# A change to a kernel

A Trainium2 kernel in raw Bass. Each change is traced through the code before it is run; then its result is given, and at the end why.

## The inputs

From the reference program:

~~~python
kernel_name = 'mk_flamingo_gated_d1_seqx_r8_929d22'
~~~

The reference program's inputs, by name, type and shape:

~~~text
x: float32 [8, 128, 128]
ctx_1024: float32 [8, 128, 128]
g_xattn: float32 [1]
g_ffn: float32 [1]
L0_xattn_Wk: float32 [128, 128]
L0_xattn_Wv: float32 [128, 128]
L0_xattn_bv: float32 [128]
L0_xattn_Wq: float32 [128, 128]
L0_xattn_bq: float32 [128]
L0_xattn_Wo: float32 [128, 128]
L0_xattn_bo: float32 [128]
L0_ffn_router_w: float32 [128, 16]
L0_ffn_expert_bias: float32 [16]
L0_ffn_shared_w1: float32 [1, 128, 512]
L0_ffn_shared_w2: float32 [1, 128, 512]
L0_ffn_shared_w3: float32 [1, 512, 128]
L0_ffn_routed_w1: float32 [16, 128, 128]
L0_ffn_routed_w2: float32 [16, 128, 128]
L0_ffn_routed_w3: float32 [16, 128, 128]
~~~

## The kernel

This version passes the check below. Parts that the changes do not touch are left out, as marked.

~~~python
from contextlib import ExitStack
import concourse.bass as bass
from concourse import mybir
F32 = mybir.dt.float32
BF16 = mybir.dt.bfloat16
I32 = mybir.dt.int32
U32 = mybir.dt.uint32
ALU = mybir.AluOpType
ACT = mybir.ActivationFunctionType
AX = mybir.AxisListType.X
P = 128
def flamingo_block(
    nc: bass.Bass,
    x: bass.AP,
    ctx_in: bass.AP,
    attn_params: bass.AP,
    row_params: bass.AP,
    shared_w: bass.AP,
    routed_w: bass.AP,
    out: bass.AP,
):
    B, S, D = x.shape
    E = routed_w.shape[0]
    H = shared_w.shape[1] // 3
    HJ = H // P
    HALF = B // 2
    SCALE = float(D) ** -0.5
    EPS = 1e-5
    TOP = 2
    DENSE = 2
    RARE = B * (E - DENSE)
    GROUP = 2
    GROUPS = RARE // GROUP
    W_RING = 16
    FIRST_DENSE = 2 * HJ
    BEFORE_LIST = FIRST_DENSE + DENSE
    CHUNKS = BEFORE_LIST + DENSE
    HID_RING = 4
    PV_BANK = (6, 2, 3, 7)
    assert S == P and D == P and HALF * P == 512 and B * E == P and RARE % GROUP == 0
    with ExitStack() as stack:
        def sb(name, shape, dt=F32):
            return stack.enter_context(nc.sbuf_tensor(name, shape, dt))
        def sem(name):
            return stack.enter_context(nc.semaphore(name))
        bank = [stack.enter_context(nc.psum_tensor(f"bank{i}", [P, 512], F32)) for i in range(8)]
# ... lines 47 to 55 left out
        ident = sb("ident", [P, P])
# ... lines 57 to 62 left out
        earlier_pair = sb("earlier_pair", [P, P], BF16)
        slot_index = sb("slot_index", [P, RARE])
        pair_int = sb("pair_int", [P, 1], I32)
        pair_f = sb("pair_f", [P, 1])
        pair_expert_int = sb("pair_expert_int", [P, 1], I32)
        pair_expert = sb("pair_expert", [P, 1])
        pair_ids = sb("pair_ids", [P, 4], BF16)
# ... lines 70 to 73 left out
        tanh_g = sb("tanh_g", [P, 2])
# ... lines 75 to 95 left out
        scores = sb("scores", [P, B, E])
# ... lines 97 to 100 left out
        chosen = sb("chosen", [P, B, E], BF16)
        gates = sb("gates", [P, 1 + B * E])
        pair_gates = gates[:, 1:1 + B * E].rearrange("p (b e) -> p b e", b=B)
        counts = sb("counts", [P, 1 + E])
# ... lines 105 to 110 left out
        is_dense = sb("is_dense", [P, 1])
        listed = sb("listed", [P, 1])
        rank = sb("rank", [P, 1])
        place = sb("place", [P, RARE + 1], BF16)
        tile_list = sb("tile_list", [4, RARE + 1], I32)
        silu_t = sb("silu_t", [P, 2, 512])
        hid = sb("hid", [P, HID_RING, 512])
        acc = sb("acc", [P, B * D])
        dense_w = sb("dense_w", [P, DENSE, 3 * P])
        tile_w = sb("tile_w", [P, W_RING, 3 * P])
        tile_silu = sb("tile_silu", [P, 2, P])
        tile_hid = sb("tile_hid", [P, 3, P])
# ... lines 123 to 129 left out
        stored = sem("stored")
# ... lines 131 to 133 left out
        route_consts_ready = sem("route_consts_ready")
# ... lines 135 to 174 left out
        route_step = sem("route_step")
        chosen_ready = sem("chosen_ready")
        counts_done = sem("counts_done")
        dense_index_ready = sem("dense_index_ready")
        listed_ready = sem("listed_ready")
        rank_done = sem("rank_done")
        place_ready = sem("place_ready")
        list_done = sem("list_done")
        list_ready = sem("list_ready")
        up_done = sem("up_done")
        silu_ready = sem("silu_ready")
        hid_ready = sem("hid_ready")
        down_done = sem("down_done")
        acc_ready = sem("acc_ready")
        dense_added = sem("dense_added")
        r_up_done = sem("r_up_done")
        r_silu_ready = sem("r_silu_ready")
        r_hid_ready = sem("r_hid_ready")
        r_down_done = sem("r_down_done")
        rare_added = sem("rare_added")
# ... lines 195 to 197 left out
        o_dram = out.rearrange("b s d -> s b d")
        acc_blocks = acc[:, :].rearrange("p (b d) -> p b d", b=B)
        def halves(h):
            return slice(h * HALF, (h + 1) * HALF)
        def twos(p):
            return slice(2 * p, 2 * p + 2)
        def half_of(k):
            return (0 if k < BEFORE_LIST else 1) if k >= FIRST_DENSE else k // HJ
        def dense_of(k):
            return (k - FIRST_DENSE) % DENSE
        def up_weights(k):
            if k < FIRST_DENSE:
                j = k % HJ
                return shared_sb[:, j * P:(j + 1) * P], shared_sb[:, H + j * P:H + (j + 1) * P]
            return dense_w[:, dense_of(k), 0:P], dense_w[:, dense_of(k), P:2 * P]
        def down_weights(k):
            if k < FIRST_DENSE:
                j = k % HJ
                return shared_sb[:, 2 * H + j * P:2 * H + (j + 1) * P]
            return dense_w[:, dense_of(k), 2 * P:3 * P]
        def down_bank(k, b):
            if k < FIRST_DENSE:
                return bank[half_of(k)]
            if k == CHUNKS - 1 and b >= 2:
                return bank[0]
            return bank[2 + dense_of(k)]
        @block.sync
        def _(sp):
            for h in range(2):
                sp.dma_start(x_sb[:, halves(h), :], x_dram[:, halves(h), :]).then_inc(x_loaded[h], 16)
            sp.dma_start(ctx_sb[:, halves(1), :], c_dram[:, halves(1), :]).then_inc(ctx_loaded[1], 16)
            sp.dma_start(shared_sb[:, :], shared_w).then_inc(shared_loaded, 16)
            sp.wait_ge(dense_index_ready, 1)
            for i in range(DENSE):
                e = sp.value_load(dense_index[0:1, i:i + 1], min_val=0, max_val=E - 1)
                sp.dma_start(dense_w[:, i, :], routed_w[bass.ds(e, 1), :, :].rearrange("e p f -> (e p) f"))\
                  .then_inc(dense_w_loaded[i], 16)
            def load_weights(t):
                if t >= W_RING:
                    sp.wait_ge(r_down_done, t - W_RING + 1)
                e = sp.value_load(tile_list[0:1, t:t + 1], min_val=0, max_val=E - 1)
                sp.dma_start(tile_w[:, t % W_RING, :], routed_w[bass.ds(e, 1), :, :].rearrange("e p f -> (e p) f"))\
                  .then_inc(tile_w_loaded[t % W_RING], 16)
            def more_groups(g):
                if g < GROUPS:
                    with sp.If(count > GROUP * g):
                        for t in range(GROUP * g, GROUP * (g + 1)):
                            load_weights(t)
                        more_groups(g + 1)
                    with sp.Else():
                        sp.wait_ge(rare_added, GROUP * g)
                else:
                    sp.wait_ge(rare_added, RARE)
            sp.wait_ge(list_ready, 1)
            count = sp.value_load(tile_list[3:4, RARE:RARE + 1], min_val=0, max_val=RARE)
            more_groups(0)
            sp.wait_ge(dense_added, DENSE * HALF)
            sp.dma_start(o_dram[:, halves(0), :], acc_blocks[:, halves(0), :]).then_inc(stored, 16)
            for q in (2, 3):
                sp.wait_ge(dense_added, (2 * DENSE - 1) * HALF + 2 * (q - 1))
                sp.dma_start(o_dram[:, twos(q), :], acc_blocks[:, twos(q), :]).then_inc(stored, 16)
            sp.wait_ge(stored, 16 * 3)
        @block.gpsimd
        def _(pool):
            pool.memset(ident[:, :], 0.0).then_inc(zeroed, 1)
            pool.wait_ge(zeroed, 1)
            pool.affine_select(out=ident[:, :], in_=ident[:, :], compare_op=ALU.not_equal, fill=1.0,
                               base=0, pattern=[[-1, P]], channel_multiplier=1).then_inc(ident_ready, 1)
            pool.memset(neg_half[:, :], -0.5).then_inc(consts_ready, 1)
            pool.memset(ones_mat[:, :], 1.0).then_inc(consts_ready, 1)
            pool.memset(ones_row[:, :], 1.0).then_inc(consts_ready, 1)
            def inverse_deviation(n, h):
                pool.wait_ge(var_ready, 2 * n + h + 1)
                pool.tensor_tensor(rstd[:, n, halves(h)], var_eps[:, n, halves(h)], neg_half[:, :], ALU.pow)\
                    .then_inc(rstd_ready, 1)
            pool.wait_ge(consts_ready, 3)
            inverse_deviation(0, 0)
            inverse_deviation(0, 1)
            pool.memset(ones_bf[:, :], 1.0).then_inc(route_consts_ready, 1)
            pool.memset(gates[:, 0:1], 0.0).then_inc(route_consts_ready, 1)
            pool.memset(pair_ids[:, 3:4], 1.0).then_inc(route_consts_ready, 1)
            pool.iota(expert_index[:, :], pattern=[[1, E]], base=0, channel_multiplier=0,
                      allow_small_or_imprecise_dtypes=True).then_inc(route_consts_ready, 1)
            pool.iota(slot_index[:, :], pattern=[[1, RARE]], base=0, channel_multiplier=0,
                      allow_small_or_imprecise_dtypes=True).then_inc(route_consts_ready, 1)
            pool.iota(pair_int[:, :], pattern=[[0, 1]], base=0, channel_multiplier=1).then_inc(route_consts_ready, 1)
            pool.iota(pair_f[:, :], pattern=[[0, 1]], base=0, channel_multiplier=1,
                      allow_small_or_imprecise_dtypes=True).then_inc(route_consts_ready, 1)
            pool.memset(earlier_pair[:, :], 1.0).then_inc(zeroed, 1)
            pool.wait_ge(zeroed, 2)
            pool.affine_select(out=earlier_pair[:, :], in_=earlier_pair[:, :], compare_op=ALU.is_gt, fill=0.0,
                               base=0, pattern=[[1, P]], channel_multiplier=-1).then_inc(route_consts_ready, 1)
            pool.wait_ge(last_part_ready, 2)
            pool.wait_ge(x_loaded[1], 16)
            pool.tensor_tensor(x2[:, B - 2:B, :], last_part[:, :, :], x_sb[:, B - 2:B, :], ALU.add).then_inc(last_x2_ready, 1)
            inverse_deviation(1, 0)
            inverse_deviation(1, 1)
        @block.scalar
        def _(act):
# ... lines 297 to 350 left out
            def share(k):
                act.wait_ge(up_done, k + 1)
                if k >= 2:
                    act.wait_ge(hid_ready, k - 1)
                nc.scalar.activation(silu_t[:, k % 2, :], bank[4 + 2 * (k % 2)][:, :], ACT.Silu).then_inc(silu_ready, 1)
            for k in range(BEFORE_LIST):
                share(k)
            def rare_silu(t):
                act.wait_ge(r_up_done, t + 1)
                if t >= 2:
                    act.wait_ge(r_hid_ready, t - 1)
                nc.scalar.activation(tile_silu[:, t % 2, :], bank[4 + t % 4][:, 0:P], ACT.Silu).then_inc(r_silu_ready, 1)
            def more_groups(g):
                if g < GROUPS:
                    with act.If(count > GROUP * g):
                        for t in range(GROUP * g, GROUP * (g + 1)):
                            rare_silu(t)
                        more_groups(g + 1)
                    with act.Else():
                        act.wait_ge(r_hid_ready, GROUP * g)
            act.wait_ge(list_ready, 1)
            count = act.value_load(tile_list[3:4, RARE:RARE + 1], min_val=0, max_val=RARE)
            more_groups(0)
            for k in range(BEFORE_LIST, CHUNKS):
                share(k)
        @block.vector
        def _(dve):
            def moments(n, src, h):
                for b in range(HALF):
                    k = HALF * h + b
                    nc.vector.bn_stats(stats[:, n, k, :], src[:, k, :]).then_inc(stats_ready, 1)
                for b in range(HALF):
                    k = HALF * h + b
                    dve.wait_ge(stats_ready, B * n + k + 1)
                    nc.vector.bn_aggr(mean_var[:, n, k, :], stats[:, n, k, :]).then_inc(moments_ready, 1)
                dve.wait_ge(moments_ready, B * n + HALF * (h + 1))
                nc.vector.tensor_scalar(var_eps[:, n, halves(h)], mean_var[:, n, halves(h), 1], EPS, None, ALU.add)\
                    .then_inc(var_ready, 1)
            def normalise(n, src, dst, blocks, ready):
                for k in blocks:
                    nc.vector.tensor_scalar(dst[:, k, :], src[:, k, :], mean_var[:, n, k, 0:1], rstd[:, n, k:k + 1],
                                            ALU.subtract, ALU.mult).then_inc(ready, 1)
            steps = [0]
            def step(ins):
                ins.then_inc(route_step, 1)
                steps[0] += 1
                dve.wait_ge(route_step, steps[0])
# ... lines 398 to 408 left out
            dve.wait_ge(route_consts_ready, 8)
            step(nc.vector.tensor_scalar(pair_expert_int[:, :], pair_int[:, :], E - 1, None, ALU.bitwise_and))
            step(nc.vector.tensor_copy(pair_expert[:, :], pair_expert_int[:, :]))
            nc.vector.tensor_copy(pair_ids[:, 0:1], pair_expert[:, :]).then_inc(route_step, 1)
            nc.vector.tensor_scalar(pair_ids[:, 1:2], pair_f[:, :], pair_expert[:, 0:1], float(S // E), ALU.subtract, ALU.mult)\
                .then_inc(route_step, 1)
            nc.vector.tensor_scalar(pair_ids[:, 2:3], pair_f[:, :], 1.0, None, ALU.add).then_inc(route_step, 1)
            steps[0] += 3
# ... lines 417 to 449 left out
            def share(k):
                dve.wait_ge(silu_ready, k + 1)
                if k >= HID_RING:
                    dve.wait_ge(down_done, k - HID_RING + 1)
                nc.vector.tensor_tensor(hid[:, k % HID_RING, :], silu_t[:, k % 2, :], bank[5 + 2 * (k % 2)][:, :], ALU.mult)\
                    .then_inc(hid_ready, 1)
            def add_residual(h):
                dve.wait_ge(down_done, HJ * (h + 1))
                nc.vector.scalar_tensor_tensor(acc_blocks[:, halves(h), :], bank[h][:, :].rearrange("p (b s) -> p b s", b=HALF),
                                               tanh_g[:, 1:2], x2[:, halves(h), :], ALU.mult, ALU.add).then_inc(acc_ready, 1)
            def add_dense(k, done):
                h, i = half_of(k), dense_of(k)
                dve.wait_ge(acc_ready, h + 1)
                if done:
                    dve.wait_ge(dense_added, done)
                for b in range(HALF):
                    if b == 0:
                        dve.wait_ge(down_done, k + 1)
                    if k == CHUNKS - 1 and b == 2:
                        dve.wait_ge(down_done, k + 2)
                    c = HALF * h + b
                    nc.vector.scalar_tensor_tensor(acc_blocks[:, c, :], down_bank(k, b)[:, b * D:(b + 1) * D],
                                                   dense_gates[:, i, c:c + 1], acc_blocks[:, c, :], ALU.mult, ALU.add)\
                        .then_inc(dense_added, 1)
# ... lines 474 to 487 left out
            step(last)
            nc.vector.tensor_tensor(chosen[:, :, :], onehot[:, 0, :, :], onehot[:, 1, :, :], ALU.add).then_inc(chosen_ready, 1)
            dve.wait_ge(chosen_ready, 1)
            step(nc.vector.scalar_tensor_tensor(pair_gates, scores[:, :, :], tanh_g[:, 1:2], chosen[:, :, :], ALU.mult, ALU.mult))
# ... lines 492 to 501 left out
            step(nc.vector.scalar_tensor_tensor(listed[:, :], is_dense[:, :], 2.0 * B * S, counts[:, 0:1], ALU.mult, ALU.is_lt))
            nc.vector.tensor_copy(place[:, RARE:RARE + 1], listed[:, :]).then_inc(listed_ready, 1)
# ... lines 504 to 509 left out
            nc.vector.tensor_scalar(place[:, 0:RARE], slot_index[:, :], rank[:, 0:1], listed[:, 0:1], ALU.is_equal, ALU.mult)\
                .then_inc(place_ready, 1)
            share(5)
            for i in range(DENSE):
# ... lines 514 to 517 left out
            share(6)
            dve.wait_ge(list_done, 1)
            nc.vector.tensor_copy(tile_list[:, :], bank[3][0:4, 128:128 + RARE + 1]).then_inc(list_ready, 1)
            share(7)
            share(8)
            add_residual(1)
            share(9)
            add_dense(8, 0)
            add_dense(9, HALF)
            def rare_hid(t):
                dve.wait_ge(r_silu_ready, t + 1)
                if t >= 3:
                    dve.wait_ge(r_down_done, t - 2)
                nc.vector.tensor_tensor(tile_hid[:, t % 3, :], tile_silu[:, t % 2, :], bank[4 + t % 4][:, P:2 * P], ALU.mult)\
                    .then_inc(r_hid_ready, 1)
            def add_rare(t):
                to = dve.value_load(tile_list[1:2, t:t + 1], min_val=0, max_val=(B - 1) * S)
                gate = dve.value_load(tile_list[2:3, t:t + 1], min_val=0, max_val=B * E)
                dve.wait_ge(r_down_done, t + 1)
                if t == 0:
                    dve.wait_ge(dense_added, DENSE * HALF)
                    dve.wait_ge(acc_ready, 2)
                else:
                    dve.wait_ge(rare_added, t)
                nc.vector.scalar_tensor_tensor(acc[:, bass.ds(to, D)], bank[t % 2][:, 0:D], gates[:, bass.ds(gate, 1)],
                                               acc[:, bass.ds(to, D)], ALU.mult, ALU.add).then_inc(rare_added, 1)
            def more_groups(g):
                if g < GROUPS:
                    with dve.If(count > GROUP * g):
                        for t in range(GROUP * g, GROUP * (g + 1)):
                            rare_hid(t)
                            if t >= 2:
                                add_rare(t - 2)
                        more_groups(g + 1)
                    with dve.Else():
                        if g:
                            add_rare(GROUP * g - 2)
                            add_rare(GROUP * g - 1)
                        dve.wait_ge(rare_added, GROUP * g)
                else:
                    add_rare(RARE - 2)
                    add_rare(RARE - 1)
                    dve.wait_ge(rare_added, RARE)
            count = dve.value_load(tile_list[3:4, RARE:RARE + 1], min_val=0, max_val=RARE)
            more_groups(0)
            share(10)
            share(11)
            add_dense(10, 0)
            add_dense(11, 3 * HALF)
        @block.tensor
        def _(pe):
            def keep_warm(n, spare=7):
                for _ in range(n):
                    nc.tensor.transpose(bank[spare][:, 0:P], ident[:, :], ident[:, :])
# ... lines 572 to 579 left out
            def turn(dst, src, h, done):
                for b in range(HALF):
                    last = nc.tensor.transpose(dst[:, b * P:(b + 1) * P], src[:, HALF * h + b, :], ident[:, :])
                last.then_inc(done, 1)
# ... lines 584 to 586 left out
            def turn_xn(h):
                pe.wait_ge(xn_ready, HALF * (h + 1))
                turn(bank[4 + h], xn, h, xn_turned)
# ... lines 590 to 639 left out
            def turn_x2n(h):
                pe.wait_ge(x2n_by_dve, 2 * (h + 1))
                pe.wait_ge(x2n_by_act, 2 * (h + 1))
                turn(bank[h], x2n, h, x2n_turned)
# ... lines 644 to 648 left out
            def share_up(k):
                if k >= 2:
                    pe.wait_ge(hid_ready, k - 1)
                h = half_of(k)
                pe.wait_ge(x2nT_ready, h + 1)
                if k >= FIRST_DENSE:
                    pe.wait_ge(dense_w_loaded[dense_of(k)], 16)
                w1, w2 = up_weights(k)
                xt = x2nT[:, h * 512:(h + 1) * 512]
                nc.tensor.matmul(bank[4 + 2 * (k % 2)][:, :], w1, xt, start=True, stop=True)
                nc.tensor.matmul(bank[5 + 2 * (k % 2)][:, :], w2, xt, start=True, stop=True).then_inc(up_done, 1)
            def share_down(k):
                pe.wait_ge(hid_ready, k + 1)
                if k == FIRST_DENSE:
                    pe.wait_ge(list_ready, 1)
                if k >= BEFORE_LIST:
                    pe.wait_ge(dense_added, HALF * (k - FIRST_DENSE - 1))
                first = k >= FIRST_DENSE or k % HJ == 0
                final = k >= FIRST_DENSE or k % HJ == HJ - 1
                for b in range(HALF):
                    opens = first and (b == 0 or (k == CHUNKS - 1 and b == 2))
                    last = nc.tensor.matmul(down_bank(k, b)[:, b * P:(b + 1) * P], hid[:, k % HID_RING, b * P:(b + 1) * P], down_weights(k),
                                            start=opens, stop=final, skip_group_check=True)
                    if b == HALF - 1 or (k == CHUNKS - 1 and b == 1):
                        last.then_inc(down_done, 1)
# ... lines 674 to 686 left out
            pe.wait_ge(route_consts_ready, 8)
# ... lines 688 to 691 left out
            share_up(4)
            share_down(3)
            share_up(5)
            share_down(4)
            pe.wait_ge(listed_ready, 1)
            nc.tensor.matmul(bank[3][:, 32:33], earlier_pair[:, :], place[:, RARE:RARE + 1], start=True, stop=True).then_inc(rank_done, 1)
            share_up(6)
            share_down(5)
            pe.wait_ge(place_ready, 1)
            nc.tensor.matmul(bank[3][0:4, 128:128 + RARE + 1], pair_ids[:, :], place[:, :], start=True, stop=True).then_inc(list_done, 1)
# ... lines 702 to 705 left out
            share_up(9)
            share_down(8)
            share_down(9)
            def rare_up(t):
                off = pe.value_load(tile_list[1:2, t:t + 1], min_val=0, max_val=(B - 1) * S)
                pe.wait_ge(tile_w_loaded[t % W_RING], 16 * (t // W_RING + 1))
                if t >= 4:
                    pe.wait_ge(r_hid_ready, t - 3)
                elif t % 2 == 0:
                    pe.wait_ge(hid_ready, FIRST_DENSE + 1 + t // 2)
                xt = x2nT[:, bass.ds(off, S)]
                dst = bank[4 + t % 4]
                nc.tensor.matmul(dst[:, 0:P], tile_w[:, t % W_RING, 0:P], xt, start=True, stop=True)
                nc.tensor.matmul(dst[:, P:2 * P], tile_w[:, t % W_RING, P:2 * P], xt, start=True, stop=True).then_inc(r_up_done, 1)
            def rare_down(t):
                pe.wait_ge(r_hid_ready, t + 1)
                if t >= 2:
                    pe.wait_ge(rare_added, t - 1)
                else:
                    pe.wait_ge(acc_ready, 2)
                nc.tensor.matmul(bank[t % 2][:, 0:D], tile_hid[:, t % 3, :], tile_w[:, t % W_RING, 2 * P:3 * P], start=True, stop=True)\
                    .then_inc(r_down_done, 1)
            def more_groups(g):
                if g < GROUPS:
                    with pe.If(count > GROUP * g):
                        for t in range(GROUP * g, GROUP * (g + 1)):
                            rare_up(t)
                            if t >= 2:
                                rare_down(t - 2)
                        more_groups(g + 1)
                    with pe.Else():
                        if g:
                            rare_down(GROUP * g - 2)
                            rare_down(GROUP * g - 1)
                        pe.wait_ge(rare_added, GROUP * g)
                else:
                    rare_down(RARE - 2)
                    rare_down(RARE - 1)
                    pe.wait_ge(rare_added, RARE)
            count = pe.value_load(tile_list[3:4, RARE:RARE + 1], min_val=0, max_val=RARE)
            more_groups(0)
            share_up(10)
            share_up(11)
            share_down(10)
            share_down(11)
_INS = ['x', 'ctx_1024']
def kernel(**inputs):
    import numpy as _np
    import concourse.bacc as _bacc
    from concourse import mybir as _mybir
    from concourse.bass_utils import run_bass_kernel_spmd as _run
    nc = _bacc.Bacc("TRN2", target_bir_lowering=False, num_devices=1)
    arrays, args = {}, []
    for name in _INS:
        a = _np.ascontiguousarray(inputs[name])
        arrays[f"in_{name}_dram"] = a
        args.append(nc.dram_tensor(f"in_{name}_dram", a.shape, _mybir.dt.from_np(a.dtype), kind="ExternalInput").ap())
    w = {k.split("_", 1)[-1]: _np.asarray(v) for k, v in inputs.items()}
    s3 = w["ffn_shared_w3"][0]
    d = s3.shape[1]
    packed = {
        "attn_params": _np.concatenate([w["xattn_Wo"], w["xattn_Wq"], w["xattn_Wk"], w["xattn_Wv"], w["xattn_bq"][:, None],
                                        w["xattn_bv"][:, None], w["ffn_router_w"]], axis=1),
        "row_params": _np.concatenate([w["xattn_bo"], w["ffn_expert_bias"], _np.asarray(inputs["g_xattn"]),
                                       _np.asarray(inputs["g_ffn"])])[None, :],
        "shared_w": _np.concatenate([w["ffn_shared_w1"][0], w["ffn_shared_w2"][0],
                                     s3.reshape(-1, d, d).transpose(1, 0, 2).reshape(d, -1)], axis=1),
        "routed_w": _np.concatenate([w["ffn_routed_w1"], w["ffn_routed_w2"], w["ffn_routed_w3"]], axis=2),
    }
    for name, a in packed.items():
        arrays[f"in_{name}_dram"] = a
        args.append(nc.dram_tensor(f"in_{name}_dram", a.shape, _mybir.dt.from_np(a.dtype), kind="ExternalInput").ap())
    shape = inputs["x"].shape
    args.append(nc.dram_tensor("out_0_dram", shape, _mybir.dt.float32, kind="ExternalOutput").ap())
    flamingo_block(nc, *args)
    r = _run(nc, [arrays], core_ids=[0])
    return r.results[0]["out_0_dram"]
~~~

## The check

Each version is built for the chip and then run in the instruction-level simulator with its race detector on. The run must end, and the outputs must be finite and agree with the reference within bounds. A version can fail by a data race, a semaphore race, a deadlock, NaN or inf, wrong values, a read of memory that it has not written, or a refusal by the build. The simulator fills memory that was never written with NaN and refuses most reads of bytes that still belong to an earlier tile.

## Change 1, to the kernel above

~~~diff
--- before.py
+++ after.py
@@ -29,15 +29,22 @@
     TOP = 2
     DENSE = 2
     RARE = B * (E - DENSE)
+    ALWAYS = 8
     GROUP = 2
-    GROUPS = RARE // GROUP
+    GROUPS = (RARE - ALWAYS) // GROUP
     W_RING = 16
     FIRST_DENSE = 2 * HJ
-    BEFORE_LIST = FIRST_DENSE + DENSE
-    CHUNKS = BEFORE_LIST + DENSE
+    CHUNKS = FIRST_DENSE + 2 * DENSE
+    ADDITIONS = [("chunk", 8), ("chunk", 9), ("tile", 0), ("tile", 1), ("chunk", 10)] \
+        + [("tile", t) for t in range(2, ALWAYS)] + [("chunk", 11)] + [("tile", t) for t in range(ALWAYS, RARE)]
+    added_before, so_far = {}, 0
+    for unit in ADDITIONS:
+        added_before[unit] = so_far
+        so_far += HALF if unit[0] == "chunk" else 1
+    ADDED_ALWAYS = added_before[("tile", ALWAYS)]
     HID_RING = 4
     PV_BANK = (6, 2, 3, 7)
-    assert S == P and D == P and HALF * P == 512 and B * E == P and RARE % GROUP == 0
+    assert S == P and D == P and HALF * P == 512 and B * E == P and (RARE - ALWAYS) % GROUP == 0
     with ExitStack() as stack:
         def sb(name, shape, dt=F32):
             return stack.enter_context(nc.sbuf_tensor(name, shape, dt))
@@ -60,13 +67,13 @@
         neg_half = sb("neg_half", [P, HALF])
         expert_index = sb("expert_index", [P, E])
         ones_bf = sb("ones_bf", [P, P], BF16)
-        earlier_pair = sb("earlier_pair", [P, P], BF16)
+        earlier_pair = sb("earlier_pair", [P, P])
         slot_index = sb("slot_index", [P, RARE])
         pair_int = sb("pair_int", [P, 1], I32)
         pair_f = sb("pair_f", [P, 1])
         pair_expert_int = sb("pair_expert_int", [P, 1], I32)
         pair_expert = sb("pair_expert", [P, 1])
-        pair_ids = sb("pair_ids", [P, 4], BF16)
+        pair_ids = sb("pair_ids", [P, 3])
         woT = sb("woT", [P, D])
         qk_w = sb("qk_w", [P, D])
         vo_w = sb("vo_w", [P, D])
@@ -99,8 +106,9 @@
         top_index = sb("top_index", [P, B, 8], U32)
         onehot = sb("onehot", [P, TOP, B, E], BF16)
         chosen = sb("chosen", [P, B, E], BF16)
-        gates = sb("gates", [P, 1 + B * E])
-        pair_gates = gates[:, 1:1 + B * E].rearrange("p (b e) -> p b e", b=B)
+        gates = sb("gates", [P, B * E])
+        pair_gates = gates[:, :].rearrange("p (b e) -> p b e", b=B)
+        gatesT = sb("gatesT", [P, P])
         counts = sb("counts", [P, 1 + E])
         most_used = sb("most_used", [P, 8])
         dense_index = sb("dense_index", [P, 8], U32)
@@ -111,8 +119,9 @@
         is_dense = sb("is_dense", [P, 1])
         listed = sb("listed", [P, 1])
         rank = sb("rank", [P, 1])
-        place = sb("place", [P, RARE + 1], BF16)
-        tile_list = sb("tile_list", [4, RARE + 1], I32)
+        place = sb("place", [P, RARE + 1])
+        tile_list = sb("tile_list", [3, RARE + 1], I32)
+        tile_gates = sb("tile_gates", [P, RARE])
         silu_t = sb("silu_t", [P, 2, 512])
         hid = sb("hid", [P, HID_RING, 512])
         acc = sb("acc", [P, B * D])
@@ -181,17 +190,20 @@
         place_ready = sem("place_ready")
         list_done = sem("list_done")
         list_ready = sem("list_ready")
+        gates_ready = sem("gates_ready")
+        gates_turned = sem("gates_turned")
+        gatesT_ready = sem("gatesT_ready")
+        tile_gates_ready = sem("tile_gates_ready")
         up_done = sem("up_done")
         silu_ready = sem("silu_ready")
         hid_ready = sem("hid_ready")
         down_done = sem("down_done")
         acc_ready = sem("acc_ready")
-        dense_added = sem("dense_added")
+        added = sem("added")
         r_up_done = sem("r_up_done")
         r_silu_ready = sem("r_silu_ready")
         r_hid_ready = sem("r_hid_ready")
         r_down_done = sem("r_down_done")
-        rare_added = sem("rare_added")
         block = stack.enter_context(nc.Block())
         x_dram = x.rearrange("b s d -> s b d")
         c_dram = ctx_in.rearrange("b s d -> s b d")
@@ -202,7 +214,7 @@
         def twos(p):
             return slice(2 * p, 2 * p + 2)
         def half_of(k):
-            return (0 if k < BEFORE_LIST else 1) if k >= FIRST_DENSE else k // HJ
+            return (k - FIRST_DENSE) // DENSE if k >= FIRST_DENSE else k // HJ
         def dense_of(k):
             return (k - FIRST_DENSE) % DENSE
         def up_weights(k):
@@ -215,6 +227,10 @@
                 j = k % HJ
                 return shared_sb[:, 2 * H + j * P:2 * H + (j + 1) * P]
             return dense_w[:, dense_of(k), 2 * P:3 * P]
+        def tile_up_bank(t):
+            return (bank[0][:, 0:2 * P], bank[0][:, 2 * P:4 * P], bank[1][:, 0:2 * P])[t % 3]
+        def tile_down_bank(t):
+            return bank[1][:, (2 + t % 2) * P:(3 + t % 2) * P]
         def down_bank(k, b):
             if k < FIRST_DENSE:
                 return bank[half_of(k)]
@@ -240,23 +256,22 @@
                   .then_inc(tile_w_loaded[t % W_RING], 16)
             def more_groups(g):
                 if g < GROUPS:
-                    with sp.If(count > GROUP * g):
-                        for t in range(GROUP * g, GROUP * (g + 1)):
+                    with sp.If(count > ALWAYS + GROUP * g):
+                        for t in range(ALWAYS + GROUP * g, ALWAYS + GROUP * (g + 1)):
                             load_weights(t)
                         more_groups(g + 1)
                     with sp.Else():
-                        sp.wait_ge(rare_added, GROUP * g)
+                        sp.wait_ge(added, ADDED_ALWAYS + GROUP * g)
                 else:
-                    sp.wait_ge(rare_added, RARE)
+                    sp.wait_ge(added, ADDED_ALWAYS + RARE - ALWAYS)
             sp.wait_ge(list_ready, 1)
-            count = sp.value_load(tile_list[3:4, RARE:RARE + 1], min_val=0, max_val=RARE)
+            for t in range(ALWAYS):
+                load_weights(t)
+            count = sp.value_load(tile_list[2:3, RARE:RARE + 1], min_val=0, max_val=RARE)
             more_groups(0)
-            sp.wait_ge(dense_added, DENSE * HALF)
-            sp.dma_start(o_dram[:, halves(0), :], acc_blocks[:, halves(0), :]).then_inc(stored, 16)
-            for q in (2, 3):
-                sp.wait_ge(dense_added, (2 * DENSE - 1) * HALF + 2 * (q - 1))
-                sp.dma_start(o_dram[:, twos(q), :], acc_blocks[:, twos(q), :]).then_inc(stored, 16)
-            sp.wait_ge(stored, 16 * 3)
+            for h in range(2):
+                sp.dma_start(o_dram[:, halves(h), :], acc_blocks[:, halves(h), :]).then_inc(stored, 16)
+            sp.wait_ge(stored, 16 * 2)
         @block.gpsimd
         def _(pool):
             pool.memset(ident[:, :], 0.0).then_inc(zeroed, 1)
@@ -274,8 +289,7 @@
             inverse_deviation(0, 0)
             inverse_deviation(0, 1)
             pool.memset(ones_bf[:, :], 1.0).then_inc(route_consts_ready, 1)
-            pool.memset(gates[:, 0:1], 0.0).then_inc(route_consts_ready, 1)
-            pool.memset(pair_ids[:, 3:4], 1.0).then_inc(route_consts_ready, 1)
+            pool.memset(pair_ids[:, 2:3], 1.0).then_inc(route_consts_ready, 1)
             pool.iota(expert_index[:, :], pattern=[[1, E]], base=0, channel_multiplier=0,
                       allow_small_or_imprecise_dtypes=True).then_inc(route_consts_ready, 1)
             pool.iota(slot_index[:, :], pattern=[[1, RARE]], base=0, channel_multiplier=0,
@@ -353,26 +367,37 @@
                 if k >= 2:
                     act.wait_ge(hid_ready, k - 1)
                 nc.scalar.activation(silu_t[:, k % 2, :], bank[4 + 2 * (k % 2)][:, :], ACT.Silu).then_inc(silu_ready, 1)
-            for k in range(BEFORE_LIST):
-                share(k)
             def rare_silu(t):
                 act.wait_ge(r_up_done, t + 1)
                 if t >= 2:
                     act.wait_ge(r_hid_ready, t - 1)
-                nc.scalar.activation(tile_silu[:, t % 2, :], bank[4 + t % 4][:, 0:P], ACT.Silu).then_inc(r_silu_ready, 1)
+                nc.scalar.activation(tile_silu[:, t % 2, :], tile_up_bank(t)[:, 0:P], ACT.Silu).then_inc(r_silu_ready, 1)
             def more_groups(g):
                 if g < GROUPS:
-                    with act.If(count > GROUP * g):
-                        for t in range(GROUP * g, GROUP * (g + 1)):
+                    with act.If(count > ALWAYS + GROUP * g):
+                        for t in range(ALWAYS + GROUP * g, ALWAYS + GROUP * (g + 1)):
                             rare_silu(t)
                         more_groups(g + 1)
                     with act.Else():
-                        act.wait_ge(r_hid_ready, GROUP * g)
+                        act.wait_ge(r_hid_ready, ALWAYS + GROUP * g)
+            for k in range(6):
+                share(k)
+                if k == 3:
+                    act.wait_ge(gates_turned, 1)
+                    nc.scalar.copy(gatesT[:, :], bank[3][:, 2 * P:3 * P]).then_inc(gatesT_ready, 1)
+            share(6)
+            share(7)
+            share(8)
+            share(9)
+            rare_silu(0)
+            rare_silu(1)
+            share(10)
+            for t in range(2, ALWAYS):
+                rare_silu(t)
+            share(11)
             act.wait_ge(list_ready, 1)
-            count = act.value_load(tile_list[3:4, RARE:RARE + 1], min_val=0, max_val=RARE)
+            count = act.value_load(tile_list[2:3, RARE:RARE + 1], min_val=0, max_val=RARE)
             more_groups(0)
-            for k in range(BEFORE_LIST, CHUNKS):
-                share(k)
         @block.vector
         def _(dve):
             def moments(n, src, h):
@@ -406,14 +431,13 @@
             for h in range(2):
                 dve.wait_ge(rstd_ready, h + 1)
                 normalise(0, x_sb, xn, range(HALF * h, HALF * (h + 1)), xn_ready)
-            dve.wait_ge(route_consts_ready, 8)
+            dve.wait_ge(route_consts_ready, 7)
             step(nc.vector.tensor_scalar(pair_expert_int[:, :], pair_int[:, :], E - 1, None, ALU.bitwise_and))
             step(nc.vector.tensor_copy(pair_expert[:, :], pair_expert_int[:, :]))
             nc.vector.tensor_copy(pair_ids[:, 0:1], pair_expert[:, :]).then_inc(route_step, 1)
             nc.vector.tensor_scalar(pair_ids[:, 1:2], pair_f[:, :], pair_expert[:, 0:1], float(S // E), ALU.subtract, ALU.mult)\
                 .then_inc(route_step, 1)
-            nc.vector.tensor_scalar(pair_ids[:, 2:3], pair_f[:, :], 1.0, None, ALU.add).then_inc(route_step, 1)
-            steps[0] += 3
+            steps[0] += 2
             for p in range(HALF):
                 dve.wait_ge(scores_done, p + 1)
                 nc.vector.reduce_max(row_max[:, twos(p)], bank[2 + p][:, 0:256].rearrange("p (b s) -> p b s", b=2), AX)\
@@ -457,11 +481,12 @@
                 dve.wait_ge(down_done, HJ * (h + 1))
                 nc.vector.scalar_tensor_tensor(acc_blocks[:, halves(h), :], bank[h][:, :].rearrange("p (b s) -> p b s", b=HALF),
                                                tanh_g[:, 1:2], x2[:, halves(h), :], ALU.mult, ALU.add).then_inc(acc_ready, 1)
-            def add_dense(k, done):
+            def add_dense(k):
                 h, i = half_of(k), dense_of(k)
                 dve.wait_ge(acc_ready, h + 1)
-                if done:
-                    dve.wait_ge(dense_added, done)
+                before = added_before[("chunk", k)]
+                if before:
+                    dve.wait_ge(added, before)
                 for b in range(HALF):
                     if b == 0:
                         dve.wait_ge(down_done, k + 1)
@@ -470,7 +495,20 @@
                     c = HALF * h + b
                     nc.vector.scalar_tensor_tensor(acc_blocks[:, c, :], down_bank(k, b)[:, b * D:(b + 1) * D],
                                                    dense_gates[:, i, c:c + 1], acc_blocks[:, c, :], ALU.mult, ALU.add)\
-                        .then_inc(dense_added, 1)
+                        .then_inc(added, 1)
+            def rare_hid(t):
+                dve.wait_ge(r_silu_ready, t + 1)
+                if t >= 3:
+                    dve.wait_ge(r_down_done, t - 2)
+                nc.vector.tensor_tensor(tile_hid[:, t % 3, :], tile_silu[:, t % 2, :], tile_up_bank(t)[:, P:2 * P], ALU.mult)\
+                    .then_inc(r_hid_ready, 1)
+            def tile_block(t):
+                return dve.value_load(tile_list[1:2, t:t + 1], min_val=0, max_val=(B - 1) * S)
+            def add_rare(t, to):
+                dve.wait_ge(r_down_done, t + 1)
+                dve.wait_ge(added, added_before[("tile", t)])
+                nc.vector.scalar_tensor_tensor(acc[:, bass.ds(to, D)], tile_down_bank(t), tile_gates[:, t:t + 1],
+                                               acc[:, bass.ds(to, D)], ALU.mult, ALU.add).then_inc(added, 1)
             dve.wait_ge(sigmoid_ready, 1)
             dve.wait_ge(rows_loaded, 16)
             step(nc.vector.tensor_tensor(sel[:, :, :], scores[:, :, :], ebias[:, None, :].to_broadcast([P, B, E]), ALU.add))
@@ -488,7 +526,8 @@
             step(last)
             nc.vector.tensor_tensor(chosen[:, :, :], onehot[:, 0, :, :], onehot[:, 1, :, :], ALU.add).then_inc(chosen_ready, 1)
             dve.wait_ge(chosen_ready, 1)
-            step(nc.vector.scalar_tensor_tensor(pair_gates, scores[:, :, :], tanh_g[:, 1:2], chosen[:, :, :], ALU.mult, ALU.mult))
+            nc.vector.scalar_tensor_tensor(pair_gates, scores[:, :, :], tanh_g[:, 1:2], chosen[:, :, :], ALU.mult, ALU.mult)\
+                .then_inc(gates_ready, 1)
             share(2)
             dve.wait_ge(counts_done, 1)
             step(nc.vector.tensor_copy(counts[:, :], bank[3][:, 0:1 + E]))
@@ -499,8 +538,10 @@
             step(nc.vector.tensor_tensor(is_first[:, :], pair_expert[:, :], dense_index[:, 0:1], ALU.is_equal))
             step(nc.vector.tensor_tensor(is_dense[:, :], pair_expert[:, :], dense_index[:, 1:2], ALU.is_equal))
             step(nc.vector.tensor_tensor(is_dense[:, :], is_dense[:, :], is_first[:, :], ALU.add))
-            step(nc.vector.scalar_tensor_tensor(listed[:, :], is_dense[:, :], 2.0 * B * S, counts[:, 0:1], ALU.mult, ALU.is_lt))
-            nc.vector.tensor_copy(place[:, RARE:RARE + 1], listed[:, :]).then_inc(listed_ready, 1)
+            nc.vector.scalar_tensor_tensor(listed[:, :], is_dense[:, :], 2.0 * B * S, counts[:, 0:1], ALU.mult, ALU.is_lt)\
+                .then_inc(listed_ready, 1)
+            dve.wait_ge(listed_ready, 1)
+            nc.vector.tensor_copy(place[:, RARE:RARE + 1], listed[:, :]).then_inc(place_ready, 1)
             step(nc.vector.tensor_tensor(dense_onehot[:, :, :], expert_index[:, None, :].to_broadcast([P, DENSE, E]),
                                          dense_index[:, 0:DENSE, None].to_broadcast([P, DENSE, E]), ALU.is_equal))
             share(4)
@@ -510,6 +551,7 @@
             nc.vector.tensor_scalar(place[:, 0:RARE], slot_index[:, :], rank[:, 0:1], listed[:, 0:1], ALU.is_equal, ALU.mult)\
                 .then_inc(place_ready, 1)
             share(5)
+            dve.wait_ge(gates_ready, 1)
             for i in range(DENSE):
                 last = nc.vector.tensor_tensor(dense_product[:, i, :, :], pair_gates,
                                                dense_onehot[:, i:i + 1, :].to_broadcast([P, B, E]), ALU.mult)
@@ -517,53 +559,47 @@
             step(nc.vector.reduce_sum(dense_gates[:, :, :], dense_product[:, :, :, :], AX))
             share(6)
             dve.wait_ge(list_done, 1)
-            nc.vector.tensor_copy(tile_list[:, :], bank[3][0:4, 128:128 + RARE + 1]).then_inc(list_ready, 1)
+            nc.vector.tensor_copy(tile_list[:, :], bank[3][0:3, 128:128 + RARE + 1]).then_inc(list_ready, 1)
+            nc.vector.tensor_copy(tile_gates[:, :], bank[3][:, 384:384 + RARE]).then_inc(tile_gates_ready, 1)
+            dve.wait_ge(list_ready, 1)
+            dve.wait_ge(tile_gates_ready, 1)
             share(7)
+            to = [tile_block(t) for t in range(2)]
             share(8)
             add_residual(1)
+            to += [tile_block(t) for t in range(2, 4)]
             share(9)
-            add_dense(8, 0)
-            add_dense(9, HALF)
-            def rare_hid(t):
-                dve.wait_ge(r_silu_ready, t + 1)
-                if t >= 3:
-                    dve.wait_ge(r_down_done, t - 2)
-                nc.vector.tensor_tensor(tile_hid[:, t % 3, :], tile_silu[:, t % 2, :], bank[4 + t % 4][:, P:2 * P], ALU.mult)\
-                    .then_inc(r_hid_ready, 1)
-            def add_rare(t):
-                to = dve.value_load(tile_list[1:2, t:t + 1], min_val=0, max_val=(B - 1) * S)
-                gate = dve.value_load(tile_list[2:3, t:t + 1], min_val=0, max_val=B * E)
-                dve.wait_ge(r_down_done, t + 1)
-                if t == 0:
-                    dve.wait_ge(dense_added, DENSE * HALF)
-                    dve.wait_ge(acc_ready, 2)
-                else:
-                    dve.wait_ge(rare_added, t)
-                nc.vector.scalar_tensor_tensor(acc[:, bass.ds(to, D)], bank[t % 2][:, 0:D], gates[:, bass.ds(gate, 1)],
-                                               acc[:, bass.ds(to, D)], ALU.mult, ALU.add).then_inc(rare_added, 1)
+            add_dense(8)
+            rare_hid(0)
+            rare_hid(1)
+            add_dense(9)
+            add_rare(0, to[0])
+            to += [tile_block(t) for t in range(4, ALWAYS)]
+            share(10)
+            add_rare(1, to[1])
+            rare_hid(2)
+            rare_hid(3)
+            add_dense(10)
+            add_rare(2, to[2])
+            for t in range(4, ALWAYS):
+                rare_hid(t)
+                add_rare(t - 1, to[t - 1])
+            share(11)
+            add_rare(ALWAYS - 1, to[ALWAYS - 1])
+            add_dense(11)
             def more_groups(g):
                 if g < GROUPS:
-                    with dve.If(count > GROUP * g):
-                        for t in range(GROUP * g, GROUP * (g + 1)):
+                    with dve.If(count > ALWAYS + GROUP * g):
+                        for t in range(ALWAYS + GROUP * g, ALWAYS + GROUP * (g + 1)):
                             rare_hid(t)
-                            if t >= 2:
-                                add_rare(t - 2)
+                            add_rare(t, tile_block(t))
                         more_groups(g + 1)
                     with dve.Else():
-                        if g:
-                            add_rare(GROUP * g - 2)
-                            add_rare(GROUP * g - 1)
-                        dve.wait_ge(rare_added, GROUP * g)
+                        dve.wait_ge(added, ADDED_ALWAYS + GROUP * g)
                 else:
-                    add_rare(RARE - 2)
-                    add_rare(RARE - 1)
-                    dve.wait_ge(rare_added, RARE)
-            count = dve.value_load(tile_list[3:4, RARE:RARE + 1], min_val=0, max_val=RARE)
+                    dve.wait_ge(added, ADDED_ALWAYS + RARE - ALWAYS)
+            count = dve.value_load(tile_list[2:3, RARE:RARE + 1], min_val=0, max_val=RARE)
             more_groups(0)
-            share(10)
-            share(11)
-            add_dense(10, 0)
-            add_dense(11, 3 * HALF)
         @block.tensor
         def _(pe):
             def keep_warm(n, spare=7):
@@ -661,8 +697,9 @@
                 pe.wait_ge(hid_ready, k + 1)
                 if k == FIRST_DENSE:
                     pe.wait_ge(list_ready, 1)
-                if k >= BEFORE_LIST:
-                    pe.wait_ge(dense_added, HALF * (k - FIRST_DENSE - 1))
+                    pe.wait_ge(tile_gates_ready, 1)
+                if k >= FIRST_DENSE + DENSE:
+                    pe.wait_ge(added, added_before[("chunk", k - DENSE)] + HALF)
                 first = k >= FIRST_DENSE or k % HJ == 0
                 final = k >= FIRST_DENSE or k % HJ == HJ - 1
                 for b in range(HALF):
@@ -684,70 +721,81 @@
             share_up(3)
             share_down(2)
             pe.wait_ge(chosen_ready, 1)
-            pe.wait_ge(route_consts_ready, 8)
+            pe.wait_ge(route_consts_ready, 7)
             nc.tensor.matmul(bank[3][:, 0:1], chosen[:, :, :].rearrange("p b e -> p (b e)"), ones_bf[:, 0:1], start=True, stop=True)
             for b in range(B):
                 last = nc.tensor.matmul(bank[3][:, 1:1 + E], ones_bf[:, :], chosen[:, b, :], start=(b == 0), stop=(b == B - 1))
             last.then_inc(counts_done, 1)
+            pe.wait_ge(gates_ready, 1)
+            nc.tensor.transpose(bank[3][:, 2 * P:3 * P], gates[:, :], ident[:, :]).then_inc(gates_turned, 1)
             share_up(4)
             share_down(3)
             share_up(5)
             share_down(4)
             pe.wait_ge(listed_ready, 1)
-            nc.tensor.matmul(bank[3][:, 32:33], earlier_pair[:, :], place[:, RARE:RARE + 1], start=True, stop=True).then_inc(rank_done, 1)
+            nc.tensor.matmul(bank[3][:, 32:33], earlier_pair[:, :], listed[:, :], start=True, stop=True).then_inc(rank_done, 1)
             share_up(6)
             share_down(5)
-            pe.wait_ge(place_ready, 1)
-            nc.tensor.matmul(bank[3][0:4, 128:128 + RARE + 1], pair_ids[:, :], place[:, :], start=True, stop=True).then_inc(list_done, 1)
+            pe.wait_ge(place_ready, 2)
+            pe.wait_ge(gatesT_ready, 1)
+            nc.tensor.matmul(bank[3][:, 384:384 + RARE], gatesT[:, :], place[:, 0:RARE], start=True, stop=True)
+            nc.tensor.matmul(bank[3][0:3, 128:128 + RARE + 1], pair_ids[:, :], place[:, :], start=True, stop=True).then_inc(list_done, 1)
             share_up(7)
             share_down(6)
             share_up(8)
             share_down(7)
-            share_up(9)
-            share_down(8)
-            share_down(9)
-            def rare_up(t):
-                off = pe.value_load(tile_list[1:2, t:t + 1], min_val=0, max_val=(B - 1) * S)
+            def rare_up(t, off):
                 pe.wait_ge(tile_w_loaded[t % W_RING], 16 * (t // W_RING + 1))
-                if t >= 4:
-                    pe.wait_ge(r_hid_ready, t - 3)
-                elif t % 2 == 0:
-                    pe.wait_ge(hid_ready, FIRST_DENSE + 1 + t // 2)
+                if t >= 3:
+                    pe.wait_ge(r_hid_ready, t - 2)
+                else:
+                    pe.wait_ge(acc_ready, 2)
+                if t >= ALWAYS:
+                    pe.wait_ge(added, ADDED_ALWAYS)
                 xt = x2nT[:, bass.ds(off, S)]
-                dst = bank[4 + t % 4]
+                dst = tile_up_bank(t)
                 nc.tensor.matmul(dst[:, 0:P], tile_w[:, t % W_RING, 0:P], xt, start=True, stop=True)
                 nc.tensor.matmul(dst[:, P:2 * P], tile_w[:, t % W_RING, P:2 * P], xt, start=True, stop=True).then_inc(r_up_done, 1)
             def rare_down(t):
                 pe.wait_ge(r_hid_ready, t + 1)
                 if t >= 2:
-                    pe.wait_ge(rare_added, t - 1)
-                else:
-                    pe.wait_ge(acc_ready, 2)
-                nc.tensor.matmul(bank[t % 2][:, 0:D], tile_hid[:, t % 3, :], tile_w[:, t % W_RING, 2 * P:3 * P], start=True, stop=True)\
+                    pe.wait_ge(added, added_before[("tile", t - 2)] + 1)
+                nc.tensor.matmul(tile_down_bank(t), tile_hid[:, t % 3, :], tile_w[:, t % W_RING, 2 * P:3 * P], start=True, stop=True)\
                     .then_inc(r_down_done, 1)
+            def tile_block(t):
+                return pe.value_load(tile_list[1:2, t:t + 1], min_val=0, max_val=(B - 1) * S)
+            share_up(9)
+            share_down(8)
+            off = [tile_block(t) for t in range(ALWAYS)]
+            rare_up(0, off[0])
+            rare_up(1, off[1])
+            share_down(9)
+            rare_down(0)
+            share_up(10)
+            rare_down(1)
+            rare_up(2, off[2])
+            rare_up(3, off[3])
+            share_down(10)
+            rare_down(2)
+            for t in range(4, ALWAYS):
+                rare_up(t, off[t])
+                rare_down(t - 1)
+            share_up(11)
+            rare_down(ALWAYS - 1)
+            share_down(11)
             def more_groups(g):
                 if g < GROUPS:
-                    with pe.If(count > GROUP * g):
-                        for t in range(GROUP * g, GROUP * (g + 1)):
-                            rare_up(t)
-                            if t >= 2:
-                                rare_down(t - 2)
+                    with pe.If(count > ALWAYS + GROUP * g):
+                        for t in range(ALWAYS + GROUP * g, ALWAYS + GROUP * (g + 1)):
+                            rare_up(t, tile_block(t))
+                            rare_down(t)
                         more_groups(g + 1)
                     with pe.Else():
-                        if g:
-                            rare_down(GROUP * g - 2)
-                            rare_down(GROUP * g - 1)
-                        pe.wait_ge(rare_added, GROUP * g)
+                        pe.wait_ge(added, ADDED_ALWAYS + GROUP * g)
                 else:
-                    rare_down(RARE - 2)
-                    rare_down(RARE - 1)
-                    pe.wait_ge(rare_added, RARE)
-            count = pe.value_load(tile_list[3:4, RARE:RARE + 1], min_val=0, max_val=RARE)
+                    pe.wait_ge(added, ADDED_ALWAYS + RARE - ALWAYS)
+            count = pe.value_load(tile_list[2:3, RARE:RARE + 1], min_val=0, max_val=RARE)
             more_groups(0)
-            share_up(10)
-            share_up(11)
-            share_down(10)
-            share_down(11)
 _INS = ['x', 'ctx_1024']
 def kernel(**inputs):
     import numpy as _np
~~~

### Trace

1. The diff, in order.
- Constants: ALWAYS=8, GROUPS=(112-8)/2=52, an ADDITIONS order with `added_before`. B=8, E=16, HALF=4 and RARE=112. CHUNKS=12 with FIRST_DENSE=8 gives HJ=4.
- Buffers: `earlier_pair`, `pair_ids` and `place` become F32. `pair_ids` has 3 columns, `gates` loses its zero column, and `gatesT` and `tile_gates` are new. `tile_list` has 3 rows.
- Semaphores: four for gates. `added` replaces `dense_added` and `rare_added`.
- Banks: tile ups go to bank 0 [0:256], bank 0 [256:512], bank 1 [0:256]. Tile downs go to bank 1 [256:384] and [384:512].
- sync: eight loads without a condition, then groups from tile 8, then two stores.
- gpsimd: one memset fewer, and the ones column moves to 2.
- scalar: a `gatesT` copy from bank 3 after share(3), and interleaved tile silus.
- vector: gates_ready, place_ready twice, `tile_gates` copy, interleaved adds.
- tensor: gate transpose, gate matmul, interleaved tiles.

2. Constants. Is route_consts_ready 7 reachable and complete? The increments are ones_bf, pair_ids, expert_index, slot_index, pair_int, pair_f and earlier_pair, which is 7. Both printed waits say 7. `steps[0] += 2` matches two `.then_inc(route_step, 1)`. Closed.

3. List values. `pair_ids` column 1 is (p - e)*8 = 128b. Column 2 is ones, so output row 2 at column RARE is the sum of `listed`, the count. Readers use `tile_list[2:3, RARE:RARE + 1]`, which matches. Columns 0 and 1 are ordered before the matmul by later DVE steps and `pe.wait_ge(place_ready, 2)`. Both place increments come from DVE, so 2 means both writes. The rank matmul reads `listed` after listed_ready, with both operands F32.

4. Gates. The transpose gives [pair, token], and the matmul with `place[:, 0:RARE]` gives [token, slot]. That matches `tile_gates[:, t:t + 1]` as a per-partition scalar. An empty slot has place 0, hence gate 0, expert 0 and offset 0, so the unconditional tiles add 0 when count is under 8. `gates` is fully written before gates_ready; `dense_product` waits on it. The routing columns of bank 3 are 0:17, 32, 128:241, 256:384 and 384:496, all disjoint. Values close.

5. Order of additions. The table gives chunk 8 at 0, chunk 9 at 4, tile 0 at 8, tile 1 at 9, chunk 10 at 10, tiles 2 to 7 at 14 to 19, chunk 11 at 20, tile 8 at 24. The DVE order is the same: add_dense(8), add_dense(9), tiles 0 and 1, add_dense(10), tiles 2 to 7, add_dense(11). ADDED_ALWAYS=24.

6. Does add_rare(0) touch half 1 before add_residual(1) has landed, since the explicit acc_ready wait is gone? `rare_up` for t<3 has `pe.wait_ge(acc_ready, 2)`. That leads through r_up_done, r_silu_ready, r_hid_ready to r_down_done 1, which add_rare(0) awaits. Closed through the chain.

7. Deadlock, walked.
- PE share_down(8) needs hid_ready 9, list_ready and tile_gates_ready. DVE gives all before or at share(8).
- rare_up(0) needs acc_ready 2, and add_residual(1) needs down_done 8, already given.
- ACT share(9) needs up_done 10, issued before share_down(8). Silus 0 and 1 need both ups, issued before share_down(9).
- DVE reaches add_dense(9) after rare_hid(1), and PE then supplies down_done 10.
- share_down(10) waits added 4. rare_down(2) waits added 9, and rare_down(3) waits 10.
- Middle trip t=5: rare_up(5) waits r_hid_ready 3. rare_down(4) waits added 15, tile 2, supplied before rare_hid(4).
- Last trip t=7: rare_up(7) waits r_hid_ready 5. rare_down(7) waits added 18. share_down(11) waits added 8 and hid_ready 12. DVE gives that at share(11), before add_rare(7). down_done 12 and 13 then serve add_dense(11).
- In groups, tile 8 waits added 24, and tile 111 waits tile 109 added. No cycle.

8. Rings. `tile_hid` has 3 slots with r_down_done t-2. `tile_silu` has 2 slots with r_hid_ready t-1. The up region of t is freed by r_hid_ready t-2, its reader at t-3. The down region is freed by tile t-2's addition. Weight slot reuse waits `r_down_done, t - W_RING + 1`. share_down(11) writes bank 0 [256:512], last used by tile 7, and hid_ready 12 follows rare_hid(7) on DVE. Bytes close.

9. Bank level, since bytes are disjoint but banks are shared. The Trainium skill's "PSUM — Partial Sum Buffer" page says two engines on one bank and quadrant collide even at disjoint columns, reads against reads included, and asks for guards by bank. Is the gate transpose apart from the counts read? PE does `last.then_inc(counts_done, 1)`, then `pe.wait_ge(gates_ready, 1)`, then transposes into `bank[3][:, 2 * P:3 * P]`. DVE does `dve.wait_ge(counts_done, 1)` and copies `bank[3][:, 0:1 + E]`. gates_ready is incremented before DVE share(2), and PE has already passed share_down(2), which needs hid_ready 3 from share(2). So gates_ready is already up and DVE has reached the counts_done wait. The transpose and the read are released by the same increment and nothing orders them. This is a bank conflict on all four quadrants.

10. Is the ACT copy of bank 3 apart from the DVE counts copy? ACT waits gates_turned; of DVE, share(3) needs only hid_ready 2. No edge leads from the counts copy, so that is a second unordered pair. The later rank matmul is ordered after the ACT copy, because share_down(4) needs hid_ready 5 and silu 5 follows the copy.

11. Tile ups. rare_up(0) writes bank 0 [0:256] and raises r_up_done 1. `rare_up(1, off[1])` follows and waits only for weights and acc_ready 2, writing bank 0 [256:512]. ACT's `tile_up_bank(0)[:, 0:P]` read is released at r_up_done 1. When the weights of tile 1 are already loaded the two overlap in bank 0. ACT silu(1) and DVE rare_hid(0) also share bank 0 with no order between them.

12. Tile downs. rare_down(1) releases add_rare(1), a DVE read of bank 1 [384:512]. PE next issues rare_up(2) into bank 1 [0:256], whose wait `acc_ready, 2` is already met. Again no order. The replaced placement had `bank[4 + t % 4]` and `bank[t % 2]`, so neighbouring tiles lay in different banks. Accumulation bits do no harm here: each tile matmul is one whole start/stop group.

13. Legality. The F32 matmuls pair F32 with F32, the transpose output is F32 in PSUM, and DVE and ACT read PSUM legally, each with one PSUM tensor input. Eight live offsets per engine is modest. `tile_gates` is awaited on DVE before use. SBUF growth is under 2 KiB per partition. Closed.

14. Weighing. Values, counts, byte rings and liveness all close. What stays open is unordered sharing of PSUM banks, met first at the gate transpose against the counts copy in bank 3. The same increment releases both there, and it recurs in banks 0 and 1 for the tiles. The forecast is a bank conflict reported as a race. The doubt is whether the detector judges by bank or only by bytes; by bytes alone, this version would likely pass.

Verdict before the run: it fails with a data race (chance of passing: 42 in 100).

### Result

The version failed with a data race.

~~~text
PsumBankConflict: PSUM bank conflict (core 0): DVE READ(bank3) and the earlier PE WRITE(bank3) both use PSUM bank 3, partitions 0-31, and nothing orders them: the earlier instruction is PE instruction #131 and engine DVE is only synchronized with PE instructions through #130.
Prior Instruction I-5595 :  PE Matmult wait:S[gates_ready]>=1 out=[dt.float32@bank3_set+256:[[512, 128], [1, 128]]] in=[dt.float32@ident_set:[[128, 128], [1, 128]], dt.float32@gates_set:[[128, 128], [1, 128]]] start_tensor_calc=True stop_tensor_calc=True is_transpose=True tile_size=(128, 128) tile_position=(0, 0)  update:S[gates_turned]++1
Current Instruction I-2923 : DVE TensorCopy wait:S[counts_done]>=1 out=[dt.float32@counts_set:[[17, 128], [1, 17]]] in=[dt.float32@bank3_set:[[512, 128], [1, 17]]]  update:S[route_step]++1
~~~

## Trying a fix

Step 9 found this fault. PE instruction #131 is its gate transpose, I-5595, writing bank3 at +256; DVE's I-2923 is its counts copy, synchronized with PE only through #130, the last counts matmul. The repair also closes steps 10, 11 and 12.

~~~diff
--- before.py
+++ after.py
@@ -185,4 +185,5 @@
         chosen_ready = sem("chosen_ready")
         counts_done = sem("counts_done")
+        counts_read = sem("counts_read")
         dense_index_ready = sem("dense_index_ready")
         listed_ready = sem("listed_ready")
@@ -229,7 +230,7 @@
             return dense_w[:, dense_of(k), 2 * P:3 * P]
         def tile_up_bank(t):
-            return (bank[0][:, 0:2 * P], bank[0][:, 2 * P:4 * P], bank[1][:, 0:2 * P])[t % 3]
+            return bank[t % 2][:, 0:2 * P]
         def tile_down_bank(t):
-            return bank[1][:, (2 + t % 2) * P:(3 + t % 2) * P]
+            return bank[t % 2][:, 2 * P:3 * P]
         def down_bank(k, b):
             if k < FIRST_DENSE:
@@ -531,5 +532,6 @@
             share(2)
             dve.wait_ge(counts_done, 1)
-            step(nc.vector.tensor_copy(counts[:, :], bank[3][:, 0:1 + E]))
+            nc.vector.tensor_copy(counts[:, :], bank[3][:, 0:1 + E]).then_inc(counts_read, 1)
+            dve.wait_ge(counts_read, 1)
             step(nc.vector.max(most_used[:, :], counts[:, 1:1 + E]))
             nc.vector.max_index(dense_index[:, :], most_used[:, :], counts[:, 1:1 + E]).then_inc(dense_index_ready, 1)
@@ -701,4 +703,6 @@
                 if k >= FIRST_DENSE + DENSE:
                     pe.wait_ge(added, added_before[("chunk", k - DENSE)] + HALF)
+                if k == CHUNKS - 1:
+                    pe.wait_ge(added, added_before[("tile", ALWAYS - 2)] + 1)
                 first = k >= FIRST_DENSE or k % HJ == 0
                 final = k >= FIRST_DENSE or k % HJ == HJ - 1
@@ -728,4 +732,5 @@
             last.then_inc(counts_done, 1)
             pe.wait_ge(gates_ready, 1)
+            pe.wait_ge(counts_read, 1)
             nc.tensor.transpose(bank[3][:, 2 * P:3 * P], gates[:, :], ident[:, :]).then_inc(gates_turned, 1)
             share_up(4)
@@ -747,6 +752,6 @@
             def rare_up(t, off):
                 pe.wait_ge(tile_w_loaded[t % W_RING], 16 * (t // W_RING + 1))
-                if t >= 3:
-                    pe.wait_ge(r_hid_ready, t - 2)
+                if t >= 2:
+                    pe.wait_ge(added, added_before[("tile", t - 2)] + 1)
                 else:
                     pe.wait_ge(acc_ready, 2)
~~~

The counts copy now precedes the transpose, and through gates_turned the ACT copy. Each tile owns bank t % 2 from its up matmuls to its addition, after which tile t + 2 may enter; chunk 11 waits for tile 6. The new waits add deadlock risk, but every awaited addition needs only work PE issued earlier. Left-out users of bank 3 and the eight live offsets per engine remain the doubt. Chance of passing: 82 in 100.

The patched version passed the check.

The pass confirms that the patched waits end without deadlock and leave no conflict reported, though the patched version was not run on a chip. It cures the fault, with no hunk proven alone. From tile 3 on, `rare_up(t)` now waits for tile t - 2's addition instead of tile t - 3's hidden product, giving up that overlap. At tile 2 that addition replaces the `acc_ready` wait. `rare_down`'s own `added` wait becomes redundant, and chunk 11's new wait was already implied by `hid_ready` 12.

## Why change 1 failed

The deciding rule is guarding PSUM by bank and quadrant, not by address, as the Trainium skill's "PSUM — Partial Sum Buffer" page has it. In the passing kernel, PE's next use of bank 3 after the counts was the rank matmul behind `listed_ready`, which follows the counts copy. By that page, an overlap on a chip raises `PSUM_COLLISION` and mostly gives the reader wrong data. Nothing here keeps the two apart in time, so a chip can meet the fault too (not run).

The trace in hindsight. Step 9 decided it, by finding that nothing orders the two accesses. Its statement that the same increment releases both, repeated in step 14, is inexact: `counts_done` releases only the DVE copy. The transpose waits for `gates_ready`, which is already up, and otherwise just follows the counts matmuls in PE's queue. The result settles step 14's doubt: the detector judges by bank, not only by bytes. Steps 10, 11 and 12 named further unordered pairs that the message does not report. They follow from the printed waits, but no run tested them alone. The patched version closes them too: `counts_read` precedes the transpose, and one bank per tile passes from `rare_up` to `add_rare`. Step 13's "Eight live offsets per engine is modest" was a guess about registers. The pass shows that the offsets build.

To carry over. When a change adds an access to a PSUM bank, even at free columns, list every other engine's access to the same bank and quadrant and find the wait that orders each one. A semaphore raised by the instruction before the new write does not cover that write.
